# A change to a kernel

A Trainium2 kernel in Tile for eight cores. Each change is traced through the code before it is run; then its result is given, and at the end why.

## The inputs

From the reference program:

~~~python
kernel_name = 'mk_adaln_d1_jaxref_r8_f9d887'
~~~

The reference program's inputs, by name, type and shape, before any split over the cores:

~~~text
L0_attn_x: bfloat16 [4, 1024, 256]
L0_attn_Wq: bfloat16 [256, 256]
L0_attn_Wk: bfloat16 [256, 64]
L0_attn_Wv: bfloat16 [256, 64]
L0_attn_Wout: bfloat16 [256, 256]
L0_ffn_gate_w: bfloat16 [64, 256]
L0_ffn_gate_bias: bfloat16 [64]
L0_ffn_w1: bfloat16 [64, 64, 256]
L0_ffn_w2: bfloat16 [64, 256, 64]
L0_ffn_shared_up: bfloat16 [256, 256]
L0_ffn_shared_down: bfloat16 [256, 256]
L0_c: bfloat16 [4, 256]
L0_wmod: bfloat16 [256, 1536]
~~~

## The kernel

This version passes the check below.

~~~python
import numpy as np
from contextlib import ExitStack
import concourse.bass as bass
import concourse.tile as tile
from concourse import mybir
from ml_dtypes import bfloat16 as npbf16
BF = mybir.dt.bfloat16
F32 = mybir.dt.float32
ACT = mybir.ActivationFunctionType
ALU = mybir.AluOpType
def input_shard_spec():
    return {
        "L0_attn_x": (("core_a", "core_b"), None, None),
        "L0_c": (("core_a", "core_b"), None),
    }
def _consts():
    ident = np.eye(128, dtype=np.float32)
    rot = np.zeros((128, 128), np.float32)
    sel = np.zeros((128, 128), np.float32)
    e16 = np.zeros((128, 128), np.float32)
    for kh in range(4):
        o = 32 * kh
        for d in range(8):
            rot[o + d + 8, o + d] = -1.0
            rot[o + d, o + d + 8] = 1.0
        sel[o + 16, kh] = 1.0
        e16[0, o + 16] = 1.0
    frac = np.arange(0, 16, 2, dtype=np.float32) / np.float32(16)
    ts = np.float32(10000.0) ** frac
    ang = np.arange(1024, dtype=np.float32)[:, None] * (np.float32(1.0) / ts)[None, :]
    cs = np.zeros((128, 2, 1024), np.float32)
    for kh in range(4):
        for d in range(16):
            cs[32 * kh + d, 0] = np.cos(ang[:, d % 8])
            cs[32 * kh + d, 1] = np.sin(ang[:, d % 8])
        cs[32 * kh + 16, 0] = 1.0
    cs2 = np.stack([cs, np.concatenate([cs[:, :, 512:], cs[:, :, :512]], axis=2)], axis=0)
    aug = np.arange(128) % 32 == 16
    onesk = np.ones((128, 128), np.float32)
    onesk[aug, :] = 0.0
    onesk[:, aug] = 0.0
    pack = np.concatenate([ident, rot, sel, e16, onesk], axis=1).astype(npbf16)
    epsc = np.zeros((128, 7), np.float32)
    epsc[:, 0] = 1e-5
    epsc[:, 1] = 1e-6
    epsc[:, 2] = np.where(aug, 1.0, 1e-6)
    epsc[:, 3] = np.where((np.arange(128) // 32) % 2 == 0, 0.0, -30000.0)
    epsc[:, 4] = np.where((np.arange(128) // 32) % 2 == 1, 0.0, -30000.0)
    epsc[:, 5] = (np.arange(128) // 32) % 2 == 0
    epsc[:, 6] = (np.arange(128) // 32) % 2 == 1
    ex = np.zeros((128, 32, 2, 64), np.float32)
    for e in range(64):
        ex[e, e % 32, e // 32, :] = 1.0
    return ident, pack, cs2.reshape(2 * 128, 2048).astype(npbf16), epsc, ex.reshape(128, 4096).astype(npbf16)
def kernel(tc, ins, outs):
    nc = tc.nc
    P = 128
    x, c_in = ins["L0_attn_x"], ins["L0_c"]
    out = outs[0]
    ident_np, pack_np, cs_np, eps_np, ex_np = _consts()
    ident32_d = nc.inline_tensor(ident_np, name="ident32")
    pack_d = nc.inline_tensor(pack_np, name="packc")
    cs_d = nc.inline_tensor(cs_np, name="cossin")
    eps_d = nc.inline_tensor(eps_np, name="epsc")
    ex_d = nc.inline_tensor(ex_np, name="expand")
    E = mybir.EngineType
    nc.scalar.preload_act_table_set("natural_log_exp_and_others")
    pid = nc.sync.partition_id()
    half = pid % 2
    with ExitStack() as es:
        cp = es.enter_context(tc.tile_pool(name="const", bufs=1))
        wk = es.enter_context(tc.tile_pool(name="work", bufs=2))
        pp = es.enter_context(tc.tile_pool(name="probs", bufs=4))
        dr = es.enter_context(tc.tile_pool(name="dram", bufs=2, space=bass.MemoryType.DRAM))
        psS = es.enter_context(tc.psum_pool(name="psS", bufs=2))
        psA = es.enter_context(tc.psum_pool(name="psA", bufs=1))
        psH = es.enter_context(tc.psum_pool(name="psH", bufs=1))
        psY = es.enter_context(tc.psum_pool(name="psY", bufs=1))
        psM = es.enter_context(tc.psum_pool(name="psM", bufs=1))
        bank = {"a": psA, "h": psH, "y": psY, "m": psM}
        def ps(tag, shape, dt, name):
            return bank[tag].tile(shape, dt, name=name, tag=tag)
        es.enter_context(tc.manual_schedule(engines={E.PE, E.Activation, E.DVE, E.Pool, E.SP}))
        mm = nc.tensor.matmul
        cT = cp.tile([P, 2], BF, name="cT")
        with nc.allow_non_contiguous_dma(reason="tiny"):
            nc.scalar.dma_start(out=cT[:], in_=c_in[0, :].rearrange("(k p) -> p k", p=P))
        wmod = cp.tile([P, 2, 1536], BF, name="wmod")
        wmv = ins["L0_wmod"].rearrange("(k p) m -> p k m", p=P)
        nc.scalar.dma_start(out=wmod[:, :, 0:512], in_=wmv[:, :, 0:512])
        eps = cp.tile([P, 7], F32, name="eps")
        nc.scalar.dma_start(out=eps[:], in_=eps_d[:, :])
        xt = cp.tile([P, 8, 256], BF, name="xt")
        nc.sync.dma_start(out=xt[:, 0:4, :], in_=x[0, bass.ds(half * 512, 512), :].rearrange("(t p) c -> p t c", p=P))
        nc.sync.dma_start(out=xt[:, 4:8, :], in_=x[0, bass.ds((1 - half) * 512, 512), :].rearrange("(t p) c -> p t c", p=P))
        pack = cp.tile([P, 640], BF, name="pack")
        nc.sync.dma_start(out=pack[:], in_=pack_d[:, :])
        ident, rot, sel, e16, onesk = (pack[:, 128 * i : 128 * i + 128] for i in range(5))
        wkv = cp.tile([P, 2, 2, 64], BF, name="wkv")
        nc.sync.dma_start(out=wkv[:, :, 0, :], in_=ins["L0_attn_Wk"].rearrange("(k p) m -> p k m", p=P))
        wqn = cp.tile([P, 2, 256], BF, name="wqn")
        nc.sync.dma_start(out=wqn[:], in_=ins["L0_attn_Wq"].rearrange("(k p) m -> p k m", p=P))
        cs = cp.tile([P, 2, 1024], BF, name="cs")
        nc.sync.dma_start(out=cs[:].rearrange("p a b -> p (a b)"), in_=cs_d[bass.ds(half * 128, 128), :])
        nc.sync.dma_start(out=wkv[:, :, 1, :], in_=ins["L0_attn_Wv"].rearrange("(k p) m -> p k m", p=P))
        nc.sync.dma_start(out=wmod[:, :, 512:1536], in_=wmv[:, :, 512:1536])
        wo = cp.tile([P, 4, 256], BF, name="wo")
        wo_v = ins["L0_attn_Wout"].rearrange("(kh g d) c -> kh d g c", kh=4, g=4)
        ones = cp.tile([P, 512], BF, name="ones")
        nc.vector.memset(ones[:], 1.0)
        wt_ = psS.tile([P, 2, 512], F32, name="warmup", tag="s")
        def warm(n, w=None):
            for _ in range(n):
                mm(wt_[:, 0, :] if w is None else w, lhsT=ones[:, 0:128], rhs=ones[:], start=True, stop=True)
        wkp = cp.tile([P, 2, 2, 4, 32], BF, name="wkp")
        nc.vector.memset(wkp[:], 0.0)
        wq = cp.tile([P, 2, 2, 4, 4, 32], BF, name="wq")
        nc.vector.memset(wq[:], 0.0)
        nc.vector.memset(wo[:], 0.0)
        va = cp.tile([P, 8, 4, 32], BF, name="va")
        nc.gpsimd.memset(va[:], 1.0)
        for kh in range(4):
            nc.sync.dma_start(out=wo[32 * kh : 32 * kh + 16, :, :], in_=wo_v[kh])
        w2d = [dr.tile([256, 1024], BF, name=f"w2d{q}", tag=f"w2d{q}", bufs=1) for q in range(4)]
        for q in range(4):
            nc.sync.dma_start(out=w2d[q][:, :].rearrange("h (e i) -> h e i", e=16), in_=ins["L0_ffn_w2"][16 * q : 16 * q + 16].rearrange("e h i -> h e i"))
        ident32 = cp.tile([P, 128], F32, name="ident32")
        nc.sync.dma_start(out=ident32[:], in_=ident32_d[:, :])
        bias = cp.tile([P, 64], BF, name="bias")
        nc.sync.dma_start(out=bias[:], in_=ins["L0_ffn_gate_bias"][:].partition_broadcast(P))
        w1T = cp.tile([P, 2, 34 * 128], BF, name="w1T")
        w2T = cp.tile([P, 34, 256], BF, name="w2T")
        gwT = cp.tile([P, 2, 64], BF, name="gwT")
        nc.sync.dma_start_transpose(out=gwT[:], in_=ins["L0_ffn_gate_w"][:, :])
        w1f = ins["L0_ffn_w1"].rearrange("e i h -> (e i) h")
        for q in range(4):
            nc.sync.dma_start_transpose(out=w1T[:, :, q * 1024 : (q + 1) * 1024], in_=w1f[q * 1024 : (q + 1) * 1024, :])
        nc.sync.dma_start_transpose(out=w1T[:, :, 4096:4352], in_=ins["L0_ffn_shared_up"][:, :])
        nc.sync.dma_start_transpose(out=w2T[:, 32:34, :], in_=ins["L0_ffn_shared_down"][:, :])
        for q in range(4):
            nc.sync.dma_start_transpose(out=w2T[:, 8 * q : 8 * q + 8, :], in_=w2d[q][:, :])
        ex = cp.tile([P, 32, 128], BF, name="ex")
        nc.sync.dma_start(out=ex[:].rearrange("p a b -> p (a b)"), in_=ex_d[:, :])
        wkv_k = wkv[:, :, 0, :].rearrange("p k (h d) -> p k h d", h=4)
        nc.gpsimd.tensor_copy(wkp[:, :, 0, :, 0:16], wkv_k)
        nc.gpsimd.tensor_copy(wkp[:, :, 1, :, 8:16], wkv_k[:, :, :, 0:8])
        nc.gpsimd.tensor_scalar(wkp[:, :, 1, :, 0:8], wkv_k[:, :, :, 8:16], -1.0, None, op0=ALU.mult)
        sce = cp.tile([P, 2], F32, name="sce")
        nc.scalar.activation(sce[:], cT[:], ACT.Exp, scale=-1.0)
        wqv = [wqn[:, k, :].rearrange("p (h g d) -> p g h d", h=4, g=4) for k in range(2)]
        for k in range(2):
            nc.scalar.copy(wq[:, k, 0, :, :, 0:16], wqv[k])
            nc.gpsimd.tensor_copy(wq[:, k, 1, :, :, 8:16], wqv[k][:, :, :, 0:8])
            nc.gpsimd.tensor_scalar(wq[:, k, 1, :, :, 0:8], wqv[k][:, :, :, 8:16], -1.0, None, op0=ALU.mult)
        sc = cp.tile([P, 2], BF, name="sc")
        modc = cp.tile([P, 8], F32, name="modc")
        gg = cp.tile([P, 2, 256], F32, name="gg")
        wog = cp.tile([P, 4, 256], BF, name="wog")
        def modcols(lo, cols, tag):
            mps = ps(tag, [P, 4], F32, "mps")
            for j, cb_ in enumerate(cols):
                for k in range(2):
                    mm(mps[:, j : j + 1], lhsT=wmod[:, k, cb_ * 128 : cb_ * 128 + 128], rhs=sc[:, k : k + 1], start=(k == 0), stop=(k == 1))
            return lambda: (
                nc.vector.tensor_copy(modc[:, lo : lo + 2], mps[:, 0:2]),
                nc.vector.tensor_scalar(modc[:, lo + 2 : lo + 4], mps[:, 2:4], 1.0, None, op0=ALU.add),
            )
        st = cp.tile([P, 8, 6], F32, name="st")
        mv = cp.tile([P, 8, 2], F32, name="mv")
        rs = cp.tile([P, 8], F32, name="rs")
        xn = wk.tile([P, 8, 256], BF, name="xn", tag="w2r", bufs=3)
        hT = cp.tile([P, 2, 1024], BF, name="hT")
        kTh = [cp.tile([P, 1024], BF, name=f"kT{i}") for i in range(2)]
        def k_fin(i, t1, ri, lo):
            nc.vector.tensor_tensor(kTh[i][:, lo : lo + 512], t1[:, 0, :], ri[:], op=ALU.mult)
        qT = cp.tile([P, 4, 4, 128], BF, name="qT")
        def bn(t):
            nc.vector.bn_stats(st[:, t, :], xt[:, t, :])
        def ag(t):
            nc.vector.bn_aggr(mv[:, t, :], st[:, t, :])
        def rstd(hf):
            s_ = slice(hf * 4, hf * 4 + 4)
            nc.scalar.activation(rs[:, s_], mv[:, s_, 1], ACT.Ln, bias=eps[:, 0:1])
            nc.scalar.activation(rs[:, s_], rs[:, s_], ACT.Exp, scale=-0.5)
        def xnorm(u, eng):
            eng.tensor_scalar(xn[:, u, :], xt[:, u, :], mv[:, u, 0:1], rs[:, u : u + 1], op0=ALU.subtract, op1=ALU.mult)
        def transposes(hf, k, tag):
            tp = ps(tag, [P, 512], BF, "tp")
            for t in range(4):
                nc.tensor.transpose(tp[:, t * 128 : t * 128 + 128], xn[:, hf * 4 + t, k * 128 : k * 128 + 128], ident)
            return tp
        def hT_dve(hf, k, tp):
            nc.vector.tensor_scalar(hT[:, k, hf * 512 : hf * 512 + 512], tp[:], modc[:, 2 + k : 3 + k], modc[:, k : k + 1], op0=ALU.mult, op1=ALU.add)
        def hT_act(hf, k, tp):
            nc.scalar.activation(hT[:, k, hf * 512 : hf * 512 + 512], tp[:], ACT.Identity, scale=modc[:, 2 + k : 3 + k], bias=modc[:, k : k + 1])
        def kproj(hf, rt, dst):
            if rt == 0:
                mm(dst, lhsT=e16, rhs=ones[:], start=True, stop=False)
            for k in range(2):
                mm(dst, lhsT=wkp[:, k, rt, :, :].rearrange("p h d -> p (h d)"), rhs=hT[:, k, hf * 512 : hf * 512 + 512], start=(k == 0 and rt == 1), stop=(k == 1))
        def vproj(hf, tag):
            vp = ps(tag, [P, 4, 64], F32, "vp")
            for t in range(4):
                for k in range(2):
                    mm(vp[:, t, :], lhsT=hT[:, k, hf * 512 + t * 128 : hf * 512 + t * 128 + 128], rhs=wkv[:, k, 1, :], start=(k == 0), stop=(k == 1))
            return vp
        def v_evac(hf, vp):
            nc.vector.tensor_copy(va[:, hf * 4 : hf * 4 + 4, :, 0:16], vp[:].rearrange("p t (h d) -> p t h d", h=4))
        def rope_mults(nm, plain, rotd, n, w, tok0, pool_t2):
            t1 = wk.tile([P, n, w], BF, name="t1" + nm, tag="t1")
            t2 = wk.tile([P, n, w], BF, name="t2" + nm, tag="t2")
            csb = [cs[:, i, tok0 : tok0 + w].unsqueeze(1).broadcast_to([P, n, w]) for i in range(2)]
            (nc.gpsimd if pool_t2 else nc.vector).tensor_tensor(t2[:], rotd.rearrange("p (n w) -> p n w", n=n), csb[1], op=ALU.mult)
            nc.vector.tensor_tensor(t1[:], plain.rearrange("p (n w) -> p n w", n=n), csb[0], op=ALU.mult)
            return t1, t2
        def rope_sum(t1, t2, eng=None):
            (eng or nc.vector).tensor_tensor(t1[:], t1[:], t2[:], op=ALU.add)
        def sumsq(sq, n, tag, w):
            ss = ps(tag, [P, w], F32, "ss")
            for g in range(n):
                mm(ss[:], lhsT=onesk, rhs=sq[:, g * w : g * w + w], start=(g == 0), stop=(g == n - 1))
            return ss
        def rinv_ln(ss, w, dim):
            ri = wk.tile([P, w], F32, name="ri", tag=f"ri{w}", bufs=1 if w == 512 else 2)
            nc.scalar.activation(ri[:], ss[:], ACT.Ln, scale=1.0 / dim, bias=eps[:, 2:3])
            return ri
        nn = cp.tile([P, 3, 512], BF, name="nn")
        nk2 = nn[:, 0:2, :].rearrange("p a t -> p (a t)")
        nq2 = nn[:, 2, :].rearrange("p (c t) -> p c t", c=4)
        def norm2(dst, ss, ri, eng=None):
            nc.vector.tensor_tensor(dst, ss[:], ri[:], op=ALU.mult)
            (eng or nc.gpsimd).tensor_tensor(dst, dst, ri[:], op=ALU.mult)
        def rinv_exp(ri, w, off=None):
            rib = wk.tile([P, w], BF, name="rib", tag=f"rib{w}", bufs=4 if w == 128 else 2)
            nc.scalar.activation(rib[:], ri[:], ACT.Exp, scale=-0.5, bias=0.0 if off is None else eps[:, 3 + off : 4 + off])
            return rib
        s_tiles, p_tiles, av_tiles = {}, {}, {}
        def S(n, s=None):
            if n >= 64:
                return
            c, kb, hp = n // 16, (n % 16) // 2, n % 2
            if s is None:
                s = psS.tile([P, 2, 512], F32, name="s", tag="s")
            for h2 in range(2):
                o = 64 * h2
                mm(s[:, h2, :], lhsT=kTh[hp][o : o + 64, kb * 128 : kb * 128 + 128], rhs=qT[o : o + 64, c, :, :].rearrange("p g t -> p (g t)"), start=True, stop=True)
            s_tiles[n] = s
        def EXP(n):
            hp = n % 2
            if hp == 0:
                p_tiles[n // 2] = pp.tile([P, 4, 512], BF, name="pt", tag="pt")
            pt = p_tiles[n // 2]
            nc.scalar.activation(pt[:, 2 * hp : 2 * hp + 2, :], s_tiles.pop(n)[:], ACT.Exp, scale=0.25)
        def AV(kk):
            c, kb = kk // 8, kk % 8
            if kb == 0:
                av_tiles[c] = ps("a", [P, 512], F32, "av")
            av, pt = av_tiles[c], p_tiles.pop(kk)
            for kh in range(4):
                mm(av[32 * kh : 32 * kh + 32, :], lhsT=va[:, kb, kh, :], rhs=pt[:, 2 * (kh % 2) + kh // 2, :], start=(kb == 0), stop=(kb == 7), tile_position=(0, 32 * kh))
        x1s, x2bs, st_ = {}, {}, {}
        def c_avs(c):
            avs = wk.tile([P, 4, 128], BF, name="avs", tag="avs")
            nc.vector.tensor_copy(avs[:].rearrange("p g t -> p (g t)"), av_tiles.pop(c)[:])
            st_["avs"] = avs
        def c_dn(c):
            avs = st_["avs"]
            dn = ps("m", [P, 4, 4], F32, "dn")
            for g in range(4):
                mm(dn[:, g, :], lhsT=avs[:, g, :], rhs=sel[:, 0:4], start=True, stop=True)
            rec = wk.tile([P, 4, 4], F32, name="rec", tag="rec")
            nc.vector.reciprocal(rec[:], dn[:])
            recb = wk.tile([P, 4, 4, 32], BF, name="recb", tag="recb")
            nc.vector.tensor_copy(recb[:], rec[:].unsqueeze(3).broadcast_to([P, 4, 4, 32]))
            st_["recb"] = recb
        def c_db(c):
            avs, recb = st_["avs"], st_["recb"]
            db = ps("m", [P, 4, 128], F32, "db")
            for g in range(4):
                mm(db[:, g, :], lhsT=recb[:, g, :, :].rearrange("p a b -> p (a b)"), rhs=ident, start=True, stop=True)
            enc = wk.tile([P, 4, 128], BF, name="enc", tag="enc")
            nc.vector.tensor_tensor(enc[:], avs[:], db[:], op=ALU.mult)
            st_["enc"] = enc
        def c_ap(c):
            enc = st_["enc"]
            ap = ps("m", [P, 256], F32, "ap")
            for g in range(4):
                mm(ap[:], lhsT=enc[:, g, :], rhs=wog[:, g, :], start=(g == 0), stop=(g == 3))
            x1 = wk.tile([P, 256], F32, name="x1", tag="x1", bufs=3)
            nc.vector.tensor_tensor(x1[:], ap[:], xt[:, c, :], op=ALU.add)
            x1s[c] = x1
            st2 = wk.tile([P, 6], F32, name="st2", tag="st2")
            mv2 = wk.tile([P, 2], F32, name="mv2", tag="mv2")
            nc.vector.bn_stats(st2[:], x1[:])
            nc.vector.bn_aggr(mv2[:], st2[:])
            st_["mv2"] = mv2
        def c_rs(c):
            r2s = wk.tile([P, 1], F32, name="r2s", tag="r2s")
            nc.scalar.activation(r2s[:], st_["mv2"][:, 1:2], ACT.Ln, bias=eps[:, 0:1])
            nc.scalar.activation(r2s[:], r2s[:], ACT.Exp, scale=-0.5)
            st_["r2s"] = r2s
        def c_x2(c):
            x2 = wk.tile([P, 256], F32, name="x2", tag="x2", bufs=1)
            nc.vector.tensor_scalar(x2[:], x1s[c][:], st_["mv2"][:, 0:1], st_["r2s"][:], op0=ALU.subtract, op1=ALU.mult)
            st_["x2"] = x2
        def c_tp2(c):
            x2 = st_["x2"]
            if c == 3:
                tps = [ps(t_, [P, 128], F32, "tp2") for t_ in "mh"]
                tps = [t_[:] for t_ in tps]
            else:
                tp = ps("m", [P, 2, 128], F32, "tp2")
                tps = [tp[:, k, :] for k in range(2)]
            for k in range(2):
                nc.tensor.transpose(tps[k], x2[:, k * 128 : k * 128 + 128], ident32[:])
            x2f = wk.tile([P, 2, 128], F32, name="x2f", tag="x2f", bufs=1)
            x2b = wk.tile([P, 2, 128], BF, name="x2b", tag="x2b")
            for k in range(2):
                if c == 3 and k == 1:
                    nc.scalar.activation(x2f[:, k, :], tps[k], ACT.Identity, scale=modc[:, 6 + k : 7 + k], bias=modc[:, 4 + k : 5 + k])
                else:
                    nc.vector.tensor_scalar(x2f[:, k, :], tps[k], modc[:, 6 + k : 7 + k], modc[:, 4 + k : 5 + k], op0=ALU.mult, op1=ALU.add)
            if c == 3:
                nc.vector.tensor_copy(x2b[:, 0, :], x2f[:, 0, :])
                nc.scalar.copy(x2b[:, 1, :], x2f[:, 1, :])
            else:
                nc.vector.tensor_copy(x2b[:], x2f[:])
            x2bs[c] = x2b
            st_["x2f"] = x2f
        gw32 = cp.tile([P, 2, 64], F32, name="gw32")
        def c_lg(c):
            x2f = st_["x2f"]
            lg = ps("m", [P, 64], F32, "lg")
            for k in range(2):
                mm(lg[:], lhsT=x2f[:, k, :], rhs=gw32[:, k, :], start=(k == 0), stop=(k == 1))
            st_["lg"] = lg
        def c_sg(c):
            scr = wk.tile([P, 64], F32, name="scr", tag="scr")
            nc.scalar.activation(scr[:], st_["lg"][:], ACT.Exp, scale=-1.0)
            st_["scr"] = scr
        def c_r1(c):
            scr = st_["scr"]
            nc.vector.tensor_scalar(scr[:], scr[:], 1.0, None, op0=ALU.add)
            nc.vector.reciprocal(scr[:], scr[:])
            sb = wk.tile([P, 64], F32, name="sb", tag="sb")
            nc.vector.tensor_tensor(sb[:], scr[:], bias[:], op=ALU.add)
            st_["sb"] = sb
        def c_r2(c):
            sb = st_["sb"]
            t8 = wk.tile([P, 8, 8], F32, name="t8", tag="t8")
            for g in range(8):
                nc.vector.max(t8[:, g, :], sb[:, g * 8 : g * 8 + 8])
            gs = wk.tile([P, 8], F32, name="gs", tag="gs")
            nc.vector.tensor_tensor(gs[:], t8[:, :, 0], t8[:, :, 1], op=ALU.add)
            gm = wk.tile([P, 8], F32, name="gm", tag="gm")
            nc.vector.max(gm[:], gs[:])
            msk = wk.tile([P, 8], F32, name="msk", tag="msk")
            nc.vector.tensor_scalar(msk[:], gs[:], gm[:, 3:4], -1e30, op0=ALU.is_lt, op1=ALU.mult)
            st_["msk"] = msk
        def c_r3(c):
            sb, msk, scr = st_["sb"], st_["msk"], st_["scr"]
            mk = wk.tile([P, 64], F32, name="mk", tag="mk")
            nc.vector.tensor_tensor(mk[:].rearrange("p (g e) -> p g e", g=8), sb[:].rearrange("p (g e) -> p g e", g=8), msk[:].unsqueeze(2).broadcast_to([P, 8, 8]), op=ALU.add)
            m8 = wk.tile([P, 8], F32, name="m8", tag="m8")
            nc.vector.max(m8[:], mk[:])
            wd = wk.tile([P, 2, 32], BF, name="wd", tag="wd")
            sm = wk.tile([P, 1], F32, name="sm", tag="sm", bufs=3)
            nc.vector.scalar_tensor_tensor(wd[:].rearrange("p t i -> p i t"), mk[:].rearrange("p (i t) -> p i t", t=2), m8[:, 5:6], scr[:].rearrange("p (i t) -> p i t", t=2), op0=ALU.is_ge, op1=ALU.mult, accum_out=sm[:])
            st_["wd"] = wd
            sms[c] = sm
        sms = {}
        def c_sm(c):
            sm = sms[c]
            nc.vector.tensor_scalar(sm[:], sm[:], 1e-20, 0.4, op0=ALU.add, op1=ALU.mult)
            nc.vector.reciprocal(sm[:], sm[:])
        wbs = {}
        wts_all = [cp.tile([P if c == 3 else 64, 128], BF, name=f"wts{c}") for c in range(4)]
        nc.gpsimd.memset(wts_all[3][:], 0.0)
        def c_wt(c):
            wtp = ps("m", [64, 128], BF, "wtp")
            nc.tensor.transpose(wtp[:], st_["wd"][:].rearrange("p t i -> p (t i)"), ident)
            wts = wts_all[c]
            nc.vector.tensor_copy(wts[0:64, :], wtp[:])
            st_["wts"] = wts
            if c < 3:
                wdr = dr.tile([64, 128], BF, name="wdr", tag="wdr")
                nc.sync.dma_start(out=wdr[:], in_=wts[0:64, :])
                wb = wk.tile([P, 32, 128], BF, name="wb", tag="sqb")
                for q in range(2):
                    for t in range(2):
                        nc.sync.dma_start(
                            out=wb[64 * t : 64 * t + 64, 16 * q : 16 * q + 16, :].rearrange("p i k -> p (i k)"),
                            in_=wdr[32 * t + 16 * q : 32 * t + 16 * q + 16, :].rearrange("i k -> (i k)").partition_broadcast(64),
                        )
                wbs[c] = wb
        sqs, ys = {}, {}
        GR = [8, 0, 1, 2, 3, 4, 5, 6, 7]
        def mm1(c, h, j, blk):
            for k in range(2):
                mm(h[:, j, :], lhsT=w1T[:, k, blk * 128 : blk * 128 + 128], rhs=x2bs[c][:, k, :], start=(k == 0), stop=(k == 1))
        def e_up(c, i, tail=False):
            b4 = GR[i]
            nb = 4 if b4 < 8 else 2
            if tail:
                h = psS.tile([P, 4, 128], F32, name="h", tag="s")
            else:
                h = ps("h" if i % 2 == 1 else "y" if c == 0 else "m", [P, 4, 128], F32, "h")
            for j in range(nb):
                mm1(c, h, j, b4 * 4 + j)
            sq = wk.tile([P, 4, 128], BF, name="sq", tag="sq", bufs=14)
            if tail:
                u = wk.tile([P, 4, 128], BF, name="u", tag="u", bufs=3)
                nc.scalar.activation(u[:, 0:nb, :], h[:, 0:nb, :], ACT.Relu)
                nc.scalar.activation(sq[:, 0:nb, :], u[:, 0:nb, :], ACT.Square)
            else:
                u = wk.tile([P, 4, 128], BF, name="u", tag="u", bufs=3)
                if c > 0 and i % 2 == 0:
                    nc.scalar.activation(u[:, 0:nb, :], h[:, 0:nb, :], ACT.Relu)
                else:
                    nc.vector.tensor_scalar(u[:, 0:nb, :], h[:, 0:nb, :], 0.0, None, op0=ALU.max)
                (nc.vector if i % 2 == 1 else nc.gpsimd).tensor_tensor(sq[:, 0:nb, :], u[:, 0:nb, :], u[:, 0:nb, :], op=ALU.mult)
            sqs[c, i] = sq
        def e_w(c, i, eng=None):
            b4 = GR[i]
            if b4 < 8:
                sq = sqs[c, i]
                (eng or nc.vector).tensor_tensor(sq[:], sq[:], wbs[c][:, b4 * 4 : b4 * 4 + 4, :], op=ALU.mult)
        def e_mm2(y, r2, j, blk, first, last):
            mm(y, lhsT=r2[:, j, :], rhs=w2T[:, blk, :], start=first, stop=last)
        gg1 = gg[:, 1, :]
        def e_down(c, i):
            b4 = GR[i]
            if i == 0:
                ys[c] = ps("y", [P, 2, 256], F32, "y")
                for j in range(2):
                    e_mm2(ys[c][:, 1, :], sqs[c, i], j, b4 * 4 + j, j == 0, j == 1)
            else:
                for j in range(4):
                    e_mm2(ys[c][:, 0, :], sqs[c, i], j, b4 * 4 + j, i == 1 and j == 0, i == 8 and j == 3)
        def e_base(c):
            t = wk.tile([P, 256], F32, name="yb", tag="yb")
            nc.vector.tensor_tensor(t[:], ys[c][:, 1, :], gg1, op=ALU.mult)
            (nc.vector if c == 3 else nc.gpsimd).tensor_tensor(t[:], t[:], x1s[c][:], op=ALU.add)
            ys[c, "b"] = t
        oall = cp.tile([P, 4, 256], BF, name="oall")
        every = [cp.tile([P, 8, 256], BF, name=f"every{c}") for c in range(4)]
        hold = {}
        def open_cc():
            hold["cc"] = es.enter_context(tc.collective(replica_groups=[list(range(8))], shared_outs=[e[:] for e in every], sems=4))
        def e_out(c):
            cc = hold["cc"]
            yo = wk.tile([P, 256], F32, name="yo", tag="yo", bufs=1)
            nc.vector.scalar_tensor_tensor(yo[:], ys[c][:, 0, :], sms[c][:], gg1, op0=ALU.mult, op1=ALU.mult)
            nc.vector.tensor_tensor(oall[:, c, :], yo[:], ys[c, "b"][:], op=ALU.add)
            hold[c] = cc.remote_dma_broadcast_einops(every[c][:], oall[:, c, :], remote_sem=cc.sems[c], repeat="R p f -> S p R f")
        def e_store(c):
            cc = hold["cc"]
            cc.wait_inc(cc.sems[c], hold[c], acquire=[every[c][:]])
            for b in range(2):
                (nc.sync if b == 0 or c < 3 else nc.scalar).dma_start(
                    out=out[2 * b : 2 * b + 2].rearrange("b (r t p) c -> t p (b r) c", p=P, r=2)[c],
                    in_=every[c][:, 4 * b : 4 * b + 4, :],
                )
        def q_proj(c, tag):
            qp = ps(tag, [P, 4, 128], F32, "qp")
            for g in range(4):
                for k in range(2):
                    mm(qp[:, g, :], lhsT=wq[:, k, 0, g, :, :].rearrange("p h d -> p (h d)"), rhs=hT[:, k, c * 128 : c * 128 + 128], start=(k == 0), stop=(k == 1))
            raw = wk.tile([P, 512], BF, name="raw", tag="raw", bufs=3)
            nc.vector.tensor_copy(raw[:], qp[:].rearrange("p g t -> p (g t)"))
            sq = wk.tile([P, 512], BF, name="sqq", tag="sqq")
            nc.vector.tensor_tensor(sq[:], raw[:], raw[:], op=ALU.mult)
            st_["q", c] = raw, sq
        def q_ss(c, tag):
            st_["qss", c] = sumsq(st_["q", c][1], 4, tag, 128)
        def q_ri(c):
            st_["qri", c] = rinv_exp(rinv_ln(st_["qss", c], 128, 256), 128)
        def q_cs(c):
            raw = st_["q", c][0][:].rearrange("p (g t) -> p g t", g=4)
            csr = wk.tile([P, 2, 128], BF, name="csr", tag="csr")
            nc.vector.tensor_tensor(csr[:], cs[:, :, c * 128 : c * 128 + 128], st_["qri", c][:].unsqueeze(1).broadcast_to([P, 2, 128]), op=ALU.mult)
            a = wk.tile([P, 4, 128], BF, name="qa", tag="t1")
            b = wk.tile([P, 4, 128], BF, name="qb", tag="t2")
            nc.vector.tensor_tensor(b[:], raw, csr[:, 1:2, :].broadcast_to([P, 4, 128]), op=ALU.mult)
            nc.gpsimd.tensor_tensor(a[:], raw, csr[:, 0:1, :].broadcast_to([P, 4, 128]), op=ALU.mult)
            st_["qab", c] = a, b
        def q_rot(c, tag):
            a, b = st_["qab", c]
            r = ps(tag, [P, 512], F32, "rq")
            mm(r[:], lhsT=rot, rhs=b[:].rearrange("p g t -> p (g t)"), start=True, stop=True)
            nc.vector.tensor_tensor(qT[:, c, :, :].rearrange("p g t -> p (g t)"), a[:].rearrange("p g t -> p (g t)"), r[:], op=ALU.add)
        for t in range(4):
            bn(t)
        nc.vector.tensor_scalar(sce[:], sce[:], 1.0, None, op0=ALU.add)
        for t in range(4):
            ag(t)
        nc.vector.reciprocal(sce[:], sce[:])
        nc.vector.tensor_tensor(sc[:], sce[:], cT[:], op=ALU.mult)
        rstd(0)
        warm(13)
        mod0 = modcols(0, [0, 1, 2, 3], "a")
        warm(4)
        bn(4)
        mod0()
        for u in range(4):
            xnorm(u, nc.vector)
        tp0 = transposes(0, 0, "h")
        tp1 = transposes(0, 1, "m")
        bn(5)
        hT_dve(0, 0, tp0)
        hT_act(0, 1, tp1)
        for t in (6, 7):
            bn(t)
        for t in range(4, 8):
            ag(t)
        rstd(1)
        warm(4)
        kp0 = psS.tile([P, 2, 512], F32, name="kp0", tag="s")
        kproj(0, 0, kp0[:, 0, :])
        sqk = wk.tile([P, 512], BF, name="sqk", tag="sqq")
        nc.scalar.activation(sqk[:], kp0[:, 0, :], ACT.Square)
        kr0 = ps("y", [P, 512], F32, "kr0")
        kproj(0, 1, kr0[:])
        qp0 = psS.tile([P, 2, 512], F32, name="qp0", tag="s")
        qr0 = ps("a", [P, 512], F32, "qr0")
        def qproj0(rt, dst):
            for g in range(4):
                for k in range(2):
                    mm(dst[:, g * 128 : g * 128 + 128], lhsT=wq[:, k, rt, g, :, :].rearrange("p h d -> p (h d)"), rhs=hT[:, k, 0:128], start=(k == 0), stop=(k == 1))
        qproj0(0, qp0[:, 0, :])
        ssk = sumsq(sqk, 1, "h", 512)
        sqq = wk.tile([P, 512], BF, name="sqq0", tag="sqq")
        nc.scalar.activation(sqq[:], qp0[:, 0, :], ACT.Square)
        k1, k2 = rope_mults("k", kp0[:, 0, :], kr0[:], 1, 512, 0, False)
        lnk = rinv_ln(ssk, 512, 64)
        qproj0(1, qr0[:])
        ssq = sumsq(sqq, 4, "m", 128)
        rope_sum(k1, k2, nc.gpsimd)
        rika = rinv_exp(lnk, 512, 0)
        lnq = rinv_ln(ssq, 128, 256)
        riq = rinv_exp(lnq, 128)
        rikb = rinv_exp(lnk, 512, 1)
        q1, q2 = rope_mults("q", qp0[:, 0, :], qr0[:], 4, 128, 0, False)
        rope_sum(q1, q2)
        k_fin(0, k1, rika, 0)
        nc.vector.tensor_tensor(qT[:, 0, :, :], q1[:], riq[:].unsqueeze(1).broadcast_to([P, 4, 128]), op=ALU.mult)
        k_fin(1, k1, rikb, 0)
        for u in range(4, 8):
            xnorm(u, nc.vector)
        vp0 = vproj(0, "y")
        w2_ = ps("a", [P, 512], F32, "warm2")
        norm2(nq2[:, 0, :], ssq, riq)
        warm(5, w2_[:])
        S(0)
        S(1)
        tp2 = transposes(1, 0, "m")
        tp3 = transposes(1, 1, "a")
        v_evac(0, vp0)
        hT_dve(1, 0, tp2)
        hT_dve(1, 1, tp3)
        norm2(nk2[:, 0:512], ssk, rika)
        fill = {}
        post = {}
        def at(n, *fs):
            fill.setdefault(n, []).extend(fs)
        def late(n, *fs):
            post.setdefault(n, []).extend(fs)
        K1 = {}
        def k1_plain():
            K1["p"] = ps("y", [P, 512], F32, "kp1")
            kproj(1, 0, K1["p"][:])
            K1["sq"] = wk.tile([P, 512], BF, name="sqk1", tag="sqq")
        def k1_rot():
            K1["r"] = ps("m", [P, 512], F32, "kr1")
            kproj(1, 1, K1["r"][:])
        def k1_sq():
            nc.scalar.activation(K1["sq"][:], K1["p"][:], ACT.Square)
        def k1_mult():
            K1["t"] = rope_mults("k1", K1["p"][:], K1["r"][:], 1, 512, 512, False)
            rope_sum(*K1["t"], nc.gpsimd)
        def k1_ss():
            K1["ss"] = sumsq(K1["sq"], 1, "h", 512)
        def k1_ri():
            ln = rinv_ln(K1["ss"], 512, 64)
            K1["ri"] = rinv_exp(ln, 512)
        def k1_norm():
            norm2(nk2[:, 512:1024], K1["ss"], K1["ri"])
        def k1_fin():
            t = K1["t"][0][:, 0, :]
            nc.vector.tensor_tensor(t, t, K1["ri"][:], op=ALU.mult)
            for i in range(2):
                nc.vector.tensor_scalar(kTh[i][:, 512:1024], t, eps[:, 5 + i : 6 + i], None, op0=ALU.mult)
        def v1():
            v_evac(1, vproj(1, "y"))
        late(0, k1_plain)
        at(1, k1_rot, k1_mult)
        at(2, k1_sq)
        late(2, k1_ss, v1)
        at(3, k1_ri)
        at(4, k1_fin, k1_norm)
        G = {}
        def mod1():
            modcols(4, [6, 7, 8, 9], "h")()
            scb = cp.tile([P, 2, 128], BF, name="scb")
            nc.vector.tensor_copy(scb[:], sc[:].unsqueeze(2).broadcast_to([P, 2, 128]))
            G["scb"] = scb
        def mod2():
            gps = ps("h", [P, 512], F32, "gps")
            for j, base in enumerate((512, 1280)):
                for k in range(2):
                    mm(gps[:, j * 256 : j * 256 + 256], lhsT=G["scb"][:, k, :], rhs=wmod[:, k, base : base + 256], start=(k == 0), stop=(k == 1))
            G["gps"] = gps
            gsg = wk.tile([P, 512], F32, name="gsg", tag="ri512", bufs=1)
            nc.vector.tensor_scalar(gsg[:], gps[:], 0.0, 2.0, op0=ALU.is_ge, op1=ALU.mult)
            nc.vector.tensor_scalar(gsg[:], gsg[:], -1.0, None, op0=ALU.add)
            G["gsg"] = gsg
        def mod3():
            gab = gg[:].rearrange("p a b -> p (a b)")
            nc.vector.tensor_tensor(gab, G["gps"][:], G["gsg"][:], op=ALU.mult)
            nc.vector.scalar_tensor_tensor(gab, gab, 0.25, G["gsg"][:], op0=ALU.max, op1=ALU.mult)
        unsafe = {}
        def fold_k():
            nc.vector.tensor_tensor(nn[0:1, 1, :], nn[0:1, 0, :], nn[0:1, 1, :], op=ALU.max)
        def fold():
            for w in (256, 128):
                nc.vector.tensor_tensor(nn[0:1, 1:3, 0:w], nn[0:1, 1:3, 0:w], nn[0:1, 1:3, w : 2 * w], op=ALU.max)
        def flag():
            mx = cp.tile([P, 2], F32, name="mx")
            nc.vector.tensor_reduce(out=mx[0:1, :], in_=nn[0:1, 1:3, 0:128], axis=mybir.AxisListType.X, op=ALU.max)
            fl = cp.tile([1, 1], mybir.dt.int32, name="fl")
            nc.vector.tensor_scalar(fl[:], mx[0:1, 0:1], mx[0:1, 1:2], 102400.0, op0=ALU.mult, op1=ALU.is_gt)
            unsafe["fl"] = fl
        def guard():
            rv = nc.values_load(unsafe["fl"][0:1, 0:1], engines=GE, min_val=0, max_val=1)
            with tc.If(rv > 0):
                subtract_max()
        GE = mybir.ALL_ENGINES
        def subtract_max():
            sh, sm_ = ps("h", [P, 512], F32, "sh"), ps("m", [P, 512], F32, "sm_")
            mx = wk.tile([P, 16, 4, 2], F32, name="mxall", tag="yo", bufs=1)
            qf = qT[:].rearrange("p c g t -> p (c g t)")
            qm = wk.tile([P, 2, 128], BF, name="qm", tag="csr")
            nc.vector.memset(qm[:], 0.0)
            with tc.For_i(0, 16, 1) as cg:
                for h2 in range(2):
                    o = 64 * h2
                    nc.vector.tensor_copy(qm[o : o + 64, h2, :], qf[o : o + 64, bass.ds(cg * 128, 128)])
                for kh in range(4):
                    for i, s_ in enumerate((sh, sm_)):
                        mm(s_[:], lhsT=qm[:, kh // 2, :], rhs=kTh[kh % 2][:, 512 * i : 512 * i + 512], start=True, stop=True)
                        nc.vector.tensor_reduce(out=mx[:, bass.ds(cg, 1), kh, i : i + 1], in_=s_[:].unsqueeze(1), axis=mybir.AxisListType.X, op=ALU.max)
            nm = wk.tile([P, 16, 4, 32], BF, name="nm", tag="w2r", bufs=3)
            nc.vector.memset(nm[:], 0.0)
            nc.vector.tensor_tensor(mx[:, :, :, 0], mx[:, :, :, 0], mx[:, :, :, 1], op=ALU.max)
            nc.vector.tensor_scalar(nm[:, :, :, 16], mx[:, :, :, 0], -1.0, None, op0=ALU.mult)
            for c in range(4):
                for g in range(4):
                    mm(sh[:, g * 128 : g * 128 + 128], lhsT=nm[:, 4 * c + g, :, :].rearrange("p a b -> p (a b)"), rhs=ident, start=True, stop=True)
                nc.vector.tensor_tensor(qT[:, c, :, :].rearrange("p g t -> p (g t)"), qT[:, c, :, :].rearrange("p g t -> p (g t)"), sh[:], op=ALU.add)
            ptg = wk.tile([P, 4, 512], BF, name="ptg", tag="w2r", bufs=3)
            for kb in range(8):
                pt = p_tiles[kb] if kb >= 6 else ptg
                for kh in range(4):
                    s_ = (sh, sm_)[kh % 2]
                    o = 64 * (kh // 2)
                    mm(s_[:], lhsT=kTh[kh % 2][o : o + 64, kb * 128 : kb * 128 + 128], rhs=qT[o : o + 64, 0, :, :].rearrange("p g t -> p (g t)"), start=True, stop=True)
                    nc.scalar.activation(pt[:, 2 * (kh % 2) + kh // 2, :], s_[:], ACT.Exp, scale=0.25)
                if kb < 6:
                    for kh in range(4):
                        mm(av_tiles[0][32 * kh : 32 * kh + 32, :], lhsT=va[:, kb, kh, :], rhs=pt[:, 2 * (kh % 2) + kh // 2, :], start=(kb == 0), stop=False, tile_position=(0, 32 * kh))
            S(16, s_tiles[16])
        def mod4():
            nc.gpsimd.tensor_tensor(wog[:], wo[:], gg[:, 0:1, :].broadcast_to([P, 4, 256]), op=ALU.mult)
        for c, n, tag in ((1, 4, "m"), (2, 5, "y"), (3, 8, "h")):
            late(n, lambda c=c, tag=tag: q_proj(c, tag))
            late(n + 2, lambda c=c, tag=tag: q_ss(c, tag))
            at(n + 4, lambda c=c: q_ri(c), lambda c=c: q_cs(c), lambda c=c: norm2(nq2[:, c, :], st_["qss", c], st_["qri", c], nc.vector))
            late(n + 6, lambda c=c, tag=tag: q_rot(c, tag))
        late(5, mod1)
        late(6, mod2)
        at(8, mod3)
        at(10, mod4)
        at(9, fold_k)
        at(13, fold, flag)
        at(15, guard)
        at(18, lambda: nc.gpsimd.tensor_copy(gw32[:], gwT[:]))
        at(21, open_cc)
        for c in range(3):
            B = 16 * (c + 1)
            F = lambda f, c=c: (lambda: f(c))
            late(B - 1, F(c_avs))
            late(B + 0, F(c_dn))
            late(B + 1, F(c_db))
            late(B + 2, F(c_ap))
            at(B + 4, F(c_rs), F(c_x2))
            late(B + 5, F(c_tp2))
            late(B + 6, F(c_lg))
            at(B + 7, F(c_sg))
            at(B + 8, F(c_r1))
            at(B + 9, F(c_r2))
            at(B + 10, F(c_r3))
            late(B + 11, F(c_wt))
            at(B + 13, F(c_sm))
            for i in range(9 if c < 2 else 6):
                at((B + 7 + i) if c == 0 else (B + 8 + (5 * i) // 4), lambda c=c, i=i: e_up(c, i))
            if c < 2:
                for i in range(9):
                    n = B + 17 + (5 * i) // 4
                    at(n - (i % 2 == 0), lambda c=c, i=i: e_w(c, i, nc.gpsimd if i % 2 == 0 else None))
                    at(n + 1, lambda c=c, i=i: e_down(c, i))
                at(B + 21, F(e_base))
                at(B + 29, F(e_out))
        at(55, lambda: e_store(0))
        for n in range(64):
            EXP(n)
            for f in fill.get(n, []):
                f()
            S(n + 2)
            if n % 4 == 3:
                AV((n - 3) // 2)
                AV((n - 1) // 2)
            for f in post.get(n, []):
                f()
        us = []
        pair = {}
        def wexp(wts, b4, dst):
            for j in range(4):
                mm(dst[:, j, :], lhsT=ex[:, b4 * 4 + j, :], rhs=wts[:], start=True, stop=True)
            return dst
        def up(b8):
            nb = 8 if b8 < 4 else 2
            h = psS.tile([P, 8, 128], F32, name="hs", tag="s")
            for j in range(nb):
                mm1(3, h, j, b8 * 8 + j)
            if len(us) % 2 == 0:
                pair["t"] = wk.tile([P, 2, 8, 128], BF, name="ut", tag="w2r", bufs=3)
            u = pair["t"][:, len(us) % 2, 0:nb, :]
            nc.scalar.activation(u, h[:, 0:nb, :], ACT.Relu)
            us.append(u)
        c_avs(3)
        wa_ = ps("a", [P, 512], F32, "warm3")
        e_up(2, 6, True)
        e_up(2, 7, True)
        c_dn(3)
        e_up(2, 8, True)
        e_down(2, 0)
        e_w(2, 1)
        e_w(2, 2, nc.gpsimd)
        c_db(3)
        e_base(2)
        e_w(2, 4, nc.gpsimd)
        e_w(2, 3)
        e_down(2, 1)
        e_down(2, 2)
        c_ap(3)
        e_w(2, 6, nc.gpsimd)
        c_rs(3)
        e_w(2, 5)
        e_down(2, 3)
        e_down(2, 4)
        e_down(2, 5)
        c_x2(3)
        e_w(2, 7)
        c_tp2(3)
        e_down(2, 6)
        e_w(2, 8)
        e_down(2, 7)
        c_lg(3)
        c_sg(3)
        up(4)
        c_r1(3)
        e_down(2, 8)
        e_out(2)
        e_store(1)
        e_store(2)
        nc.gpsimd.tensor_tensor(us[0], us[0], us[0], op=ALU.mult)
        up(0)
        nc.gpsimd.tensor_tensor(us[1], us[1], us[1], op=ALU.mult)
        up(1)
        nc.gpsimd.tensor_tensor(us[2], us[2], us[2], op=ALU.mult)
        c_r2(3)
        up(2)
        nc.scalar.activation(us[3], us[3], ACT.Square)
        up(3)
        c_r3(3)
        c_wt(3)
        wts3 = st_["wts"]
        pend = {}
        def wnew(b4):
            pend[b4] = wexp(wts3, b4, ps("hma"[b4 % 3], [P, 4, 128], F32, "wbp"))
        def wmul(b4):
            wbp = pend.pop(b4)
            r2 = us[1 + b4 // 2][:, (b4 % 2) * 4 : (b4 % 2) * 4 + 4, :]
            if b4 % 2 == 1:
                wsb = wk.tile([P, 4, 128], BF, name="wsb", tag="wsb")
                nc.scalar.copy(wsb[:], wbp[:])
                wbp = wsb
            nc.vector.tensor_tensor(r2, r2, wbp[:], op=ALU.mult)
        def down(b4):
            r2 = us[1 + b4 // 2][:, (b4 % 2) * 4 : (b4 % 2) * 4 + 4, :]
            for j in range(4):
                e_mm2(yt[:, 0, :], r2, j, b4 * 4 + j, b4 == 0 and j == 0, b4 == 7 and j == 3)
        yt = ps("y", [P, 2, 256], F32, "y")
        ys[3] = yt
        wnew(0)
        wnew(1)
        for j in range(2):
            e_mm2(yt[:, 1, :], us[0], j, 32 + j, j == 0, j == 1)
        nc.scalar.activation(us[4][:, 0:4, :], us[4][:, 0:4, :], ACT.Square)
        wmul(0)
        nc.vector.tensor_tensor(us[4][:, 4:8, :], us[4][:, 4:8, :], us[4][:, 4:8, :], op=ALU.mult)
        wnew(2)
        wmul(1)
        c_sm(3)
        for b4 in range(8):
            if b4 + 3 < 8:
                wnew(b4 + 3)
            down(b4)
            if b4 + 2 < 8:
                wmul(b4 + 2)
            if b4 == 1:
                e_base(3)
        e_out(3)
        e_store(3)
~~~

## The check

Each version is built for the chip and then run in the instruction-level simulator with its race detector on. The run must end, and the outputs must be finite and agree with the reference within bounds. A version can fail by a data race, a semaphore race, a deadlock, NaN or inf, wrong values, a read of memory that it has not written, or a refusal by the build. The simulator fills memory that was never written with NaN and refuses most reads of bytes that still belong to an earlier tile. Tile gives a tile its slot at its first write; tiles of one tag take their slots in the order in which the code first writes them, while other ready work may be reordered; a deadlock over slots is found when the kernel is built.

## Change 1, to the kernel above

~~~diff
--- before.py
+++ after.py
@@ -593,10 +593,11 @@
         def v1():
             v_evac(1, vproj(1, "y"))
         late(0, k1_plain)
-        at(1, k1_rot, k1_mult)
-        at(2, k1_sq)
-        late(2, k1_ss, v1)
+        at(1, k1_rot)
+        at(2, k1_sq, k1_mult)
+        late(2, k1_ss)
         at(3, k1_ri)
+        late(3, v1)
         at(4, k1_fin, k1_norm)
         G = {}
         def mod1():
@@ -665,23 +666,23 @@
                     o = 64 * (kh // 2)
                     mm(s_[:], lhsT=kTh[kh % 2][o : o + 64, kb * 128 : kb * 128 + 128], rhs=qT[o : o + 64, 0, :, :].rearrange("p g t -> p (g t)"), start=True, stop=True)
                     nc.scalar.activation(pt[:, 2 * (kh % 2) + kh // 2, :], s_[:], ACT.Exp, scale=0.25)
-                if kb < 6:
+                for start, stop in [(False, True), (True, False)] if kb == 0 else [(False, False)] if kb < 6 else []:
                     for kh in range(4):
-                        mm(av_tiles[0][32 * kh : 32 * kh + 32, :], lhsT=va[:, kb, kh, :], rhs=pt[:, 2 * (kh % 2) + kh // 2, :], start=(kb == 0), stop=False, tile_position=(0, 32 * kh))
+                        mm(av_tiles[0][32 * kh : 32 * kh + 32, :], lhsT=va[:, kb, kh, :], rhs=pt[:, 2 * (kh % 2) + kh // 2, :], start=start, stop=stop, tile_position=(0, 32 * kh))
             S(16, s_tiles[16])
         def mod4():
             nc.gpsimd.tensor_tensor(wog[:], wo[:], gg[:, 0:1, :].broadcast_to([P, 4, 256]), op=ALU.mult)
-        for c, n, tag in ((1, 4, "m"), (2, 5, "y"), (3, 8, "h")):
+        for c, n, tag in ((1, 3, "m"), (2, 4, "y"), (3, 7, "h")):
             late(n, lambda c=c, tag=tag: q_proj(c, tag))
             late(n + 2, lambda c=c, tag=tag: q_ss(c, tag))
             at(n + 4, lambda c=c: q_ri(c), lambda c=c: q_cs(c), lambda c=c: norm2(nq2[:, c, :], st_["qss", c], st_["qri", c], nc.vector))
             late(n + 6, lambda c=c, tag=tag: q_rot(c, tag))
-        late(5, mod1)
-        late(6, mod2)
-        at(8, mod3)
-        at(10, mod4)
-        at(9, fold_k)
-        at(13, fold, flag)
+        at(5, mod1)
+        at(6, mod2)
+        at(7, mod3)
+        at(9, mod4)
+        at(10, fold_k)
+        at(12, fold, flag)
         at(15, guard)
         at(18, lambda: nc.gpsimd.tensor_copy(gw32[:], gwT[:]))
         at(21, open_cc)
~~~

### Trace

1. The diff in order.
 - Hunk 1a: `k1_mult` moves from fill slot 1 to fill slot 2, behind `k1_sq`. It touches PSUM tags y (`kp1`) and m (`kr1`), and SBUF tags t1 and t2.
 - Hunk 1b: `v1` moves from post slot 2 to post slot 3. It touches tag y (`vp`) and `va[:, 4:8]`.
 - Hunk 2a: in `subtract_max`, kb = 0 now runs two passes of four matmuls into `av_tiles[0]`, with flags (False, True) and then (True, False). kb 1..5 keep (False, False) and kb 6, 7 run none.
 - Hunk 2b: the q pipelines start at 3, 4, 7 instead of 4, 5, 8. Tags m, y, h, raw, sqq, csr, t1, t2, rib128 and ri128 are involved.
 - Hunk 2c: `mod1`/`mod2` move from post 5, 6 to fill 5, 6. `mod3` goes 8 to 7, `mod4` 10 to 9, `fold_k` 9 to 10, and `fold, flag` 13 to 12. Tags h and ri512, and tiles `nn`, `gg`, `wog` and `modc`, are involved.

2. The schedule per trip is `EXP(n)`, fill[n], `S(n + 2)`, two AVs if n % 4 == 3, then post[n]. The new order reads:
 - post 0 `k1_plain`; fill 1 `k1_rot`; fill 2 `k1_sq`, `k1_mult`; post 2 `k1_ss`;
 - fill 3 `k1_ri`; post 3 `v1`, then `q_proj(1)`; fill 4 `k1_fin`, `k1_norm`; post 4 `q_proj(2)`;
 - fill 5 `mod1`; post 5 `q_ss(1)`; fill 6 `mod2`; post 6 `q_ss(2)`;
 - fill 7 q_ri/q_cs/norm of 1, then `mod3`; post 7 `q_proj(3)`; fill 8 q_ri/q_cs/norm of 2;
 - fill 9 `mod4`; post 9 `q_rot(1)`, `q_ss(3)`; fill 10 `fold_k`; post 10 `q_rot(2)`;
 - fill 11 q_ri/q_cs/norm of 3; fill 12 `fold`, `flag`; post 13 `q_rot(3)`; fill 15 `guard`.
 `late(3, v1)` is registered before the q loop, so `v1` precedes `q_proj(1)`.

3. Tag y has one slot, so does any first write come before the last read of its predecessor? `kp1` is written at post 0 and read at fill 2 by `k1_sq` (Scalar) and `k1_mult` (Vector). `vp` is written at post 3 and copied out by `v_evac` in the same call. `qp` of c = 2 follows at post 4 and is copied to `raw` in that call. `ss` of c = 2 is written at post 6 and last read by norm2 at fill 8. `rq` comes at post 10 and is read in its own call. Every release precedes the next writer in program order, so `manual_schedule` leaves no slot cycle on y. Had `v1` stayed ahead of `k1_mult` this would have failed; it was moved later.

4. Tag m: `kr1` is written at fill 1 and read at fill 2 by `k1_mult`. `qp` of c = 1 is written at post 3. Its `ss` is written at post 5 and read at fill 7 by Ln and norm2; its `rq` is written at post 9. After that come `sm_` at 15 and `dn` at 16. Ordered.

5. Tag h holds the tight part, because `mod1`, `mod2` and `q_proj(3)` all moved. `K1["ss"]` is written at post 2 and read by `rinv_ln` at fill 3 and by `norm2(nk2[:, 512:1024], K1["ss"], K1["ri"])` at fill 4. `mps` of `mod1` is written at fill 5, one slot after that last read, and its lambda is called at once. `gps` is written at fill 6, read by `gsg` there and by `mod3` at fill 7. `qp` of c = 3 is written at post 7, and post runs after fill, so `mod3` is already issued. `ss` of c = 3 spans post 9 to fill 11, `rq` is at post 13, and `sh` is at 15. It closes, although each margin is one position.

6. SBUF rotation.
 - t1 and t2 (two slots): the first-write order is k, q, k1, qa1, qa2, qa3. qa1 at fill 7 takes a slot of k or q, both used before the loop. qa2 at fill 8 needs k1, last read by `k1_fin` at fill 4. qa3 at fill 11 needs qa1, read by `q_rot(1)` at post 9.
 - sqq (two slots): `sqk1` is written at fill 2 and read at post 2. Then c = 1 at post 3, c = 2 at post 4 (replacing `sqk1`), and c = 3 at post 7 (replacing c = 1, read at post 5).
 - ri512 (one slot): `ln` is written and read at fill 3; `gsg` comes at fill 6, and `mod3` still reads it at 7 with no later taker in between.
 - rib512 (two slots): `K1["ri"]` at fill 3 takes the slot of `rikb`, whose last reader is the `k_fin` before the loop.
 - raw has three slots for three users. csr: c = 3 at fill 11 takes the slot of c = 1, read at fill 7.
 None is taken early.

7. Do moved producers still precede their consumers in the code? Names first: `G["scb"]` is set at 5 and used at 6; `G["gps"]` and `G["gsg"]` are set at 6 and used at 7; `K1["ss"]` is set at post 2 and used at fill 3; `st_["qss", c]` is set at n + 2 and read at n + 4. Data next: `S(8)`, issued in trip 6, first reads `kTh[...][512:]`, which `k1_fin` writes at fill 4. `AV(4)` in trip 11 first reads `va[:, 4]`, written at post 3. `S(16)` in trip 14 reads `qT[:, 1]`, written at post 9. `c_ap(0)` at post 18 reads `wog`, written at 9 from `gg`, which `mod3` wrote at 7. `q_proj` reads only `hT[:, :, 0:512]`, ready before the loop.

8. The overflow bound: does `fold` see every norm? `fold_k` at 10 merges `nn[0:1, 0, :]` with `nn[0:1, 1, :]`, the latter written at fill 4 by `k1_norm`. `nq2[:, 3, :]` sits in `nn[:, 2, 384:512]` and is written at fill 11. `fold` at 12 takes columns 256:512 into 0:256, then 128:256 into 0:128. All four q chunks are in before it, and `flag` reads columns 0:128 afterwards. The margin of one slot is enough, since Tile tracks these tile accesses across engines.

9. The new matmul passes. At `guard` in trip 15, AVs 0..5 have run (trips 3, 7, 11), with AV(6) and AV(7) still to come, so the group in `av_tiles[0]` is open. With kb = 0, pass one adds to all four quadrants with start False, stop True, then pass two overwrites with start True. Could pass two clear what another group needs? The Trainium skill's PSUM page states that the first-matmul flag clears bits over the bank and the written quadrants only. Each kh writes 32 partitions, one quadrant, so kh = 1 does not disturb kh = 0. That page also says the last-matmul flag has no effect on hardware. The sum after pass two is exactly kb 0; kb 1..5 add to it, and AV(6), AV(7) add the last two, with AV(7) stopping. The extra product in pass one is discarded.

10. Legality of those passes: the operands are the ones already used (`va` bf16, `ptg` bf16), `ptg` is fully written by the four exponentials before pass one, and the output slice matches `tile_position`. The conditional iterable is valid Python, yielding two, one or zero pairs. If the branch is skipped at run time, the open group simply continues into AV(6).

11. Same-bank engine conflicts: `k1_sq` (Scalar) and `k1_mult` (Vector) both read bank y in fill 2. The PSUM page makes overlapping reads by two engines an error, but Tile orders same-bank accesses of different engines within a tile. Placing `k1_mult` second only delays it behind the square. No data dependency from the square back to Vector work later in the trip exists, so no cycle arises.

12. Weighing: no fault was found. The riskiest access is `q_proj(3)` writing bank h at post 7 against `mod3` reading `gps` there; `at(7, mod3)` in the same trip's fill closes it. The next riskiest is the reopened accumulation group, closed by `(True, False)` following `(False, True)` over the same quadrants. The forecast is that the version passes.

Verdict before the run: it passes the check (chance of passing: 93 in 100).

### Result

The version passed the check.

## Why change 1 passed

A near version deadlocked:

~~~text
concourse.bass_interp.DeadlockException: Deadlock detected!
Tile sm__666 (needed by I-664, BassTileConditionalBlock from kernel.py::635) is waiting for a slot of tag 'm' of pool 'psM' (bufs=1); all of that tag's slots are held by gps_629.
If the tiles on a line above must be live at the same time, raise bufs= for their tag or give some of them another tag.
Core 0, ins I-816, InstMatmult from kernel.py::246 deadlocked waiting for instruction I-713, InstTensorTensor from kernel.py::659 to complete in instruction I-816
Core 0, ins I-816, InstMatmult from kernel.py::246 deadlocked waiting for instruction I-664, BassTileConditionalBlock from kernel.py::635 to start in instruction I-816
[cut]
~~~

From that version to this one:

~~~diff
--- before.py
+++ after.py
@@ -596,15 +596,16 @@
         at(1, k1_rot)
         at(2, k1_sq, k1_mult)
-        late(2, k1_ss, v1)
+        late(2, k1_ss)
         at(3, k1_ri)
+        late(3, v1)
         at(4, k1_fin, k1_norm)
         G = {}
         def mod1():
-            modcols(4, [6, 7, 8, 9], "m")()
+            modcols(4, [6, 7, 8, 9], "h")()
             scb = cp.tile([P, 2, 128], BF, name="scb")
             nc.vector.tensor_copy(scb[:], sc[:].unsqueeze(2).broadcast_to([P, 2, 128]))
             G["scb"] = scb
         def mod2():
-            gps = ps("m", [P, 512], F32, "gps")
+            gps = ps("h", [P, 512], F32, "gps")
             for j, base in enumerate((512, 1280)):
                 for k in range(2):
@@ -666,21 +667,22 @@
                     mm(s_[:], lhsT=kTh[kh % 2][o : o + 64, kb * 128 : kb * 128 + 128], rhs=qT[o : o + 64, 0, :, :].rearrange("p g t -> p (g t)"), start=True, stop=True)
                     nc.scalar.activation(pt[:, 2 * (kh % 2) + kh // 2, :], s_[:], ACT.Exp, scale=0.25)
-                if kb < 6:
+                for start, stop in [(False, True), (True, False)] if kb == 0 else [(False, False)] if kb < 6 else []:
                     for kh in range(4):
-                        mm(av_tiles[0][32 * kh : 32 * kh + 32, :], lhsT=va[:, kb, kh, :], rhs=pt[:, 2 * (kh % 2) + kh // 2, :], start=(kb == 0), stop=False, tile_position=(0, 32 * kh))
+                        mm(av_tiles[0][32 * kh : 32 * kh + 32, :], lhsT=va[:, kb, kh, :], rhs=pt[:, 2 * (kh % 2) + kh // 2, :], start=start, stop=stop, tile_position=(0, 32 * kh))
             S(16, s_tiles[16])
         def mod4():
             nc.gpsimd.tensor_tensor(wog[:], wo[:], gg[:, 0:1, :].broadcast_to([P, 4, 256]), op=ALU.mult)
-        for c, n, tag in ((1, 4, "m"), (2, 5, "y"), (3, 7, "h")):
+        for c, n, tag in ((1, 3, "m"), (2, 4, "y"), (3, 7, "h")):
             late(n, lambda c=c, tag=tag: q_proj(c, tag))
             late(n + 2, lambda c=c, tag=tag: q_ss(c, tag))
             at(n + 4, lambda c=c: q_ri(c), lambda c=c: q_cs(c), lambda c=c: norm2(nq2[:, c, :], st_["qss", c], st_["qri", c], nc.vector))
             late(n + 6, lambda c=c, tag=tag: q_rot(c, tag))
-        late(11, mod1)
-        late(12, mod2)
-        at(9, fold_k)
+        at(5, mod1)
+        at(6, mod2)
+        at(7, mod3)
+        at(9, mod4)
+        at(10, fold_k)
         at(12, fold, flag)
         at(15, guard)
-        at(16, mod3, mod4)
         at(18, lambda: nc.gpsimd.tensor_copy(gw32[:], gwT[:]))
         at(21, open_cc)
~~~

The easiest break is the single slot of PSUM tags h and m at `guard`, whose arm `subtract_max` first writes `sh` (tag h) and `sm_` (tag m) at trip 15. Every earlier holder must have its last read before that trip.

`at(6, mod2)` writes `gps` on tag h and `at(7, mod3)` reads it last. Post 7's `q_proj(3)` then takes the bank, and `q_rot(3)` reads its own tile at post 13, so h is free at 15. On m, `rq` of chunk 1 is read inside `q_rot` at post 9.

The near version put `gps` on m at post 12 by `late(12, mod2)` and read it at `at(16, mod3, mod4)`, after `at(15, guard)`. So `sm_` needed a slot that only a reader behind the conditional block could release. The message names exactly this: `sm__666` waits for tag 'm', held by `gps_629`, at I-664. The waits of I-816 follow from it: counted in the printed code, line 246 is the matmul of `S` and line 659 the add into `qT` inside `subtract_max`, so that matmul waits for a block that cannot start.

The rule comes from the code (`psM` with `bufs=1`, `manual_schedule`) and the message: where the new tile's first writer is in the conditional block, the old tile's last reader must precede that block in the kept order. The build found the cycle, so no program existed.

On a chip. No chip run of this version is shown, and a pass in the simulator leaves that open.

The trace in hindsight. The forecast was right. Step 5 decided it, with step 4 for tag m: `gps` ends at fill 7, before `sh` and `sm_` at 15.

Step 3, "Had `v1` stayed ahead of `k1_mult`", is false: `v1` was at post 2, which already follows fill 2, so it was never ahead.

Step 5, "each margin is one position", is false: `qp` of c = 3 is read at post 7 and `ss` written at post 9; `rq` is read at post 13 and `sh` written at fill 15.

The run settles that the slot orders of steps 3 to 6 build without a cycle and that the two-pass kb = 0 builds; whether the guarded arm executed is not shown.

To carry over. When producers and consumers of a one-slot PSUM tag are rescheduled around a conditional block under a manual schedule, list the tiles that the block itself first writes and check that the last reader of each tag's current holder comes before the block.
